# A change to a kernel

A Trainium2 kernel in Tile for eight cores. Each change is traced through the code before it is run; then its result is given, and at the end why.

## The inputs

From the reference program:

~~~python
kernel_name = 'mk_prb_d1_jaxref_r4_bb15a5'
~~~

The reference program's inputs, by name, type and shape, before any split over the cores:

~~~text
L0_attn_x: bfloat16 [2, 2048, 256]
L0_attn_w_down_q: bfloat16 [128, 256]
L0_attn_w_down_kv: bfloat16 [128, 256]
L0_attn_w_up_q: bfloat16 [1024, 128]
L0_attn_w_up_k: bfloat16 [1024, 128]
L0_attn_w_up_v: bfloat16 [1024, 128]
L0_attn_w_out: bfloat16 [256, 1024]
L0_attn_ln_scale: bfloat16 [256]
L0_attn_ln_bias: bfloat16 [256]
L0_ffn_router_w: bfloat16 [256, 16]
L0_ffn_w_gate_up: bfloat16 [16, 256, 512]
L0_ffn_w_down: bfloat16 [16, 256, 256]
~~~

## The kernel

This version passes the check below.

~~~python
import numpy as np
import concourse.bass as bass
from concourse import mybir
F32 = mybir.dt.float32
F16 = mybir.dt.float16
BF16 = mybir.dt.bfloat16
AF = mybir.ActivationFunctionType
ALU = mybir.AluOpType
AX = mybir.AxisListType
EPS = 1e-5
U32 = mybir.dt.uint32
I32 = mybir.dt.int32
def input_shard_spec():
    return {
        "L0_attn_x": ("core_a", ("core_b", "hbm"), None),
        "L0_attn_w_up_q": (("core_b", "hbm"), None),
        "L0_attn_w_up_k": (("core_b", "hbm"), None),
        "L0_attn_w_up_v": (("core_b", "hbm"), None),
    }
def _rope_tables():
    inv = (1.0 / 10000.0 ** (np.arange(0, 64, 2, dtype=np.float32) / 64)).astype(np.float32)
    t = np.arange(2048, dtype=np.float32)
    fr = np.outer(t, inv)
    cos = np.concatenate([np.cos(fr), np.cos(fr)], -1)[:, ::2]
    sin = np.concatenate([np.sin(fr), np.sin(fr)], -1)[:, ::2]
    idx = (np.arange(128) % 64) // 2
    return cos[:, idx].T.astype(np.float16), sin[:, idx].T.astype(np.float16)
def kernel(tc, ins, outs):
    nc = tc.nc
    x, out = ins["L0_attn_x"], outs[0]
    cos_np, sin_np = _rope_tables()
    cos_d = nc.inline_tensor(np.ascontiguousarray(cos_np), name="rope_cos")
    sin_d = nc.inline_tensor(np.ascontiguousarray(sin_np), name="rope_sin")
    id_d = nc.inline_tensor(np.eye(128, dtype=np.float16), name="ident16")
    tri = np.triu(np.ones((16, 16))).T.reshape(-1)
    rc_np = np.concatenate(
        [np.arange(16), 64 * np.arange(8), tri, np.arange(128), np.repeat(np.arange(32), 16)]
    ).astype(np.float16)
    rc_d = nc.inline_tensor(np.tile(rc_np, (128, 1)), name="route_const")
    up_d = nc.inline_tensor(np.triu(np.ones((128, 128)), 1).astype(np.float16), name="upper16")
    tok_d = nc.inline_tensor(
        (np.arange(128)[:, None] + 128 * np.arange(4)[None, :]).astype(np.float32), name="tok_ids"
    )
    xnd = nc.dram_tensor("xn_scratch", [512, 256], F16)
    ys = nc.dram_tensor("ys_scratch", [2048, 256], F16)
    pid_pe = nc.tensor.partition_id()
    a_pe = nc.tensor.snap((pid_pe // 4) * 4)
    from contextlib import ExitStack
    with ExitStack() as es:
        cp = es.enter_context(tc.sbuf_pool(name="const", bufs=1))
        wp = es.enter_context(tc.sbuf_pool(name="work", bufs=2))
        pb = es.enter_context(tc.sbuf_pool(name="pt", bufs=4))
        ps = es.enter_context(tc.psum_pool(name="ps", bufs=1))
        def psB(shape=(128, 512), dt=F32):
            return ps.tile(list(shape), dt, name="psR", tag="R", bufs=6)
        po = [ps.tile([128, 2, 2, 65], F32, name=f"psO{r}") for r in range(2)]
        def warm(n):
            t = psB()
            for _ in range(n):
                nc.tensor.matmul(t[:], wrm[:, 0:128], wrm[:], start=True, stop=True)
        ms = ExitStack()
        ms.enter_context(tc.manual_schedule(engines=None))
        wrm = cp.tile([128, 512], F16, name="wrm")
        nc.vector.memset(wrm[:], 0.0)
        dm = cp.tile([128, 2], F32, name="dm")
        nc.gpsimd.memset(dm[:], 1.0)
        nc.scalar.activation(dm[:, 0:1], dm[:, 1:2], AF.Sqrt)
        xo = cp.tile([128, 4, 256], BF16, name="xo")
        xov = x[0].rearrange("(g p) d -> p g d", p=128)
        for b in range(2):
            nc.sync.dma_start(out=xo[:, 2 * b : 2 * b + 2, :], in_=xov[:, 2 * b : 2 * b + 2, :])
        id16 = cp.tile([128, 128], F16, name="id16")
        nc.sync.dma_start(out=id16[:], in_=id_d[:, :])
        lnr = cp.tile([4, 128], BF16, name="lnr")
        nc.sync.dma_start(out=lnr[0:2, :], in_=ins["L0_attn_ln_scale"][:].rearrange("(h p) -> h p", p=128))
        nc.sync.dma_start(out=lnr[2:4, :], in_=ins["L0_attn_ln_bias"][:].rearrange("(h p) -> h p", p=128))
        wdn = cp.tile([128, 2, 256], BF16, name="wdn")
        nc.sync.dma_start(out=wdn[:, 1, :], in_=ins["L0_attn_w_down_kv"][:, :])
        nc.sync.dma_start(out=wdn[:, 0, :], in_=ins["L0_attn_w_down_q"][:, :])
        wup = cp.tile([128, 3, 2, 128], BF16, name="wup")
        for i, n in ((1, "k"), (0, "q"), (2, "v")):
            nc.sync.dma_start(
                out=wup[:, i, :, :], in_=ins[f"L0_attn_w_up_{n}"][:, :].rearrange("(a p) c -> p a c", p=128)
            )
        rw = cp.tile([128, 2, 16], BF16, name="rw")
        nc.scalar.dma_start(out=rw[:], in_=ins["L0_ffn_router_w"][:, :].rearrange("(k p) e -> p k e", p=128))
        rc = cp.tile([128, 920], F16, name="rc")
        nc.scalar.dma_start(out=rc[:], in_=rc_d[:, :])
        upper = cp.tile([128, 128], F16, name="upper")
        nc.scalar.dma_start(out=upper[:], in_=up_d[:, :])
        tok = cp.tile([128, 4], F32, name="tok")
        nc.scalar.dma_start(out=tok[:], in_=tok_d[:, :])
        cosT = cp.tile([128, 2048], F16, name="cosT")
        sinT = cp.tile([128, 2048], F16, name="sinT")
        nc.sync.dma_start(out=cosT[:], in_=cos_d[:, :])
        nc.sync.dma_start(out=sinT[:], in_=sin_d[:, :])
        wout = wp.tile([128, 2, 1024], BF16, name="wout", tag="wgu", bufs=4)
        nc.sync.dma_start(out=wout[:], in_=ins["L0_attn_w_out"][:, :].rearrange("(k p) e -> p k e", p=128))
        ones = cp.tile([128, 128], F16, name="ones")
        nc.gpsimd.memset(ones[:], 1.0)
        one = cp.tile([128, 128], F16, name="one")
        nc.gpsimd.memset(one[:], 0.0)
        nc.gpsimd.memset(one[0:1, :], 1.0)
        nc.gpsimd.memset(one[64:65, :], 1.0)
        NBQ = 4
        bq = [cp.tile([128, 256], F16, name=f"bq{i}") for i in range(NBQ)]
        for i in range(NBQ):
            nc.gpsimd.memset(bq[i][:], 0.0)
        va = cp.tile([128, 16, 4, 65], F16, name="va")
        nc.gpsimd.memset(va[:, :, :, 64:65], 1.0)
        warm(9)
        qg = [cp.tile([128, 128], F16, name="cq0"), cp.tile([128, 3, 128], F16, name="cq1")]
        ckv = cp.tile([128, 512], F16, name="ckv")
        cRk = cp.tile([128, 8, 512], F16, name="cRk")
        cRq0 = cp.tile([128, 8, 128], F16, name="cRq0")
        cRq1 = cp.tile([128, 8, 3, 128], F16, name="cRq1")
        ots = [cp.tile([128, 8, 2, 128], F16, name=f"ot{g}") for g in range(4)]
        recvs = [cp.tile([128, 8, 256], F16, name=f"recv{g}") for g in range(4)]
        fins = [cp.tile([128, 256], BF16, name=f"fin{g}") for g in range(4)]
        evs = [cp.tile([128, 8, 256], BF16, name=f"every{g}") for g in range(4)]
        cc = es.enter_context(
            tc.collective(replica_groups=[list(range(8))], shared_outs=[t[:] for t in [cRk, cRq0, cRq1] + recvs + evs], sems=11)
        )
        st = cp.tile([128, 4, 6], F32, name="st")
        mv = cp.tile([128, 4, 2], F32, name="mv")
        idb = cp.tile([128, 128], BF16, name="idb")
        for t in range(4):
            nc.vector.bn_stats(st[:, t, :], xo[:, t, :])
            if t == 1:
                nc.vector.tensor_copy(idb[:], id16[:])
        for t in range(4):
            nc.vector.bn_aggr(mv[:, t, :], st[:, t, :])
        rs = cp.tile([128, 2, 4], F32, name="rs")
        nc.vector.tensor_scalar(rs[:, 0, :], mv[:, :, 1], 1.0 + EPS, EPS * EPS, op0=ALU.mult, op1=ALU.add)
        nc.vector.tensor_scalar(rs[:, 1, :], mv[:, :, 1], EPS, None, op0=ALU.add)
        nc.scalar.activation(rs[:], rs[:], AF.Sqrt)
        plr = psB([128, 4], BF16)
        nc.tensor.transpose(plr[:], lnr[:], idb[0:4, 0:4])
        lnf = cp.tile([128, 4], F32, name="lnf")
        nc.vector.tensor_copy(lnf[:], plr[:])
        lnb = cp.tile([128, 2], BF16, name="lnb")
        nc.vector.tensor_copy(lnb[:], plr[:, 2:4])
        nc.vector.reciprocal(rs[:], rs[:])
        wds = cp.tile([128, 2, 2, 128], F16, name="wds")
        wdu = cp.tile([128, 2, 2, 128], BF16, name="wdu")
        cbias = cp.tile([128, 2], F32, name="cbias")
        for i in (1, 0):
            pw = psB([128, 2, 128], BF16)
            for h in range(2):
                nc.tensor.transpose(pw[:, h, :], wdn[:, i, h * 128 : h * 128 + 128], idb[:])
            nc.scalar.copy(wdu[:, i], pw[:])
        xh = cp.tile([128, 4, 256], F16, name="xh")
        base = cp.tile([128, 4, 256], F32, name="base")
        xn16 = cp.tile([128, 4, 256], F16, name="xn16")
        for t in range(4):
            nc.vector.tensor_scalar(
                xh[:, t, :], xo[:, t, :], mv[:, t, 0:1], rs[:, 0, t : t + 1], op0=ALU.subtract, op1=ALU.mult
            )
        pcs = {}
        for i in (1, 0):
            pcs[i] = psB([128, 1], F32)
            for h in range(2):
                nc.tensor.matmul(pcs[i][:], wdu[:, i, h, :], lnb[:, h : h + 1], start=h == 0, stop=h == 1)
        warm(2)
        xhT = [cp.tile([128, 512], F16, name=f"xhT{h}") for h in range(2)]
        for h in range(2):
            nc.vector.tensor_scalar(wds[:, 1, h, :], wdu[:, 1, h, :], lnf[:, h : h + 1], None, op0=ALU.mult)
        for h in range(2):
            pt = psB([128, 512], F16)
            for t in range(4):
                nc.tensor.transpose(pt[:, t * 128 : t * 128 + 128], xh[:, t, h * 128 : h * 128 + 128], id16[:])
            if h == 0:
                nc.scalar.copy(xhT[0][:], pt[:])
            else:
                nc.vector.tensor_copy(xhT[1][:], pt[:])
        for i in (1, 0):
            nc.vector.tensor_copy(cbias[:, i : i + 1], pcs[i][:])
        for h in range(2):
            nc.vector.tensor_scalar(wds[:, 0, h, :], wdu[:, 0, h, :], lnf[:, h : h + 1], None, op0=ALU.mult)
        pc = psB()
        for h in range(2):
            nc.tensor.matmul(pc[:], wds[:, 1, h, :], xhT[h][:], start=h == 0, stop=h == 1)
        nc.scalar.activation(ckv[:], pc[:], AF.Identity, bias=cbias[:, 1:2])
        cc.remote_dma_broadcast_einops(cRk[:], ckv[:], remote_sem=cc.sems[8], repeat="R p f -> S p R f")
        cc.wait_inc(cc.sems[8], 16, acquire=[cRk[:]])
        pc = psB()
        for h in range(2):
            nc.tensor.matmul(pc[:], wds[:, 0, h, :], xhT[h][:], start=h == 0, stop=h == 1)
        nc.scalar.activation(qg[0][:], pc[:, 0:128], AF.Identity, bias=cbias[:, 0:1])
        cc.remote_dma_broadcast_einops(cRq0[:], qg[0][:], remote_sem=cc.sems[9], repeat="R p f -> S p R f")
        cc.wait_inc(cc.sems[9], 16, acquire=[cRq0[:]])
        nc.scalar.activation(
            qg[1][:], pc[:, 128:512].rearrange("p (g f) -> p g f", g=3), AF.Identity, bias=cbias[:, 0:1]
        )
        cc.remote_dma_broadcast_einops(
            cRq1[:].rearrange("p r g f -> p r (g f)"),
            qg[1][:].rearrange("p g f -> p (g f)"),
            remote_sem=cc.sems[10],
            repeat="R p f -> S p R f",
        )
        cc.wait_inc(cc.sems[10], 16, acquire=[cRq1[:]])
        for t in range(4):
            nc.vector.tensor_scalar(
                xn16[:, t, :], xo[:, t, :], mv[:, t, 0:1], rs[:, 1, t : t + 1], op0=ALU.subtract, op1=ALU.mult
            )
        nc.sync.dma_start(out=xnd[:, :].rearrange("(g p) d -> p g d", p=128), in_=xn16[:])
        def base_init(t):
            nc.gpsimd.tensor_scalar(
                base[:, t, :], xo[:, t, :], mv[:, t, 0:1], rs[:, 1, t : t + 1], op0=ALU.subtract, op1=ALU.mult
            )
            nc.gpsimd.tensor_tensor(base[:, t, :], base[:, t, :], xo[:, t, :], op=ALU.add)
        wuT = cp.tile([128, 2, 2, 256], F16, name="wuT")
        wvT = cp.tile([128, 256], F16, name="wvT")
        for i in (1, 0, 2):
            pw = psB([128, 2, 128], BF16)
            for h in range(2):
                nc.tensor.transpose(pw[:, h, :], wup[:, i, h, :], idb[:])
            pwf = pw[:].rearrange("p a b -> p (a b)")
            if i == 2:
                nc.scalar.copy(wvT[:], pwf)
            else:
                sc = 0.125 if i == 0 else 1.0
                nc.scalar.activation(wuT[:, i, 0, :], pwf, AF.Copy, scale=sc)
                src = wuT[:, i, 0, :].rearrange("p (i two) -> p i two", two=2)
                dst = wuT[:, i, 1, :].rearrange("p (i two) -> p i two", two=2)
                nc.vector.tensor_scalar(dst[:, :, 0:1], src[:, :, 1:2], -1.0, None, op0=ALU.mult)
                nc.vector.tensor_copy(dst[:, :, 1:2], src[:, :, 0:1])
        qT = [cp.tile([128, 4, 4, 128], F16, name=f"qT{j}") for j in range(2)]
        kT = [cp.tile([128, 2048], F16, name=f"kT{j}") for j in range(2)]
        woT = cp.tile([128, 8, 256], BF16, name="woT")
        def rope(i, j, n, mode):
            pr = []
            for r in range(2):
                p_ = psB((128, 4, 128))
                if i == 1:
                    rhs = cRk[:, bass.ds(a_pe + n, 1), :].rearrange("p o f -> p (o f)")
                else:
                    rhs = cRq1[:, bass.ds(a_pe, 4), n - 1, :] if n else cRq0[:, bass.ds(a_pe, 4), :]
                nc.tensor.matmul(p_[:], wuT[:, i, r, j * 128 : j * 128 + 128], rhs, start=True, stop=True)
                pr.append(p_)
            if i == 1:
                dst = kT[j][:, n * 512 : n * 512 + 512].rearrange("p (c f) -> p c f", c=4)
                tabs = [t[:, n * 512 : n * 512 + 512].rearrange("p (c f) -> p c f", c=4) for t in (cosT, sinT)]
            else:
                dst = qT[j][:, n]
                tabs = [
                    t[:].rearrange("p (c g f) -> p g c f", c=4, g=4)[:, n] for t in (cosT, sinT)
                ]
            tt = [wp.tile([128, 4, 128], F16, name=f"t{r}") for r in range(2)]
            ev = [wp.tile([128, 4, 128], F16, name=f"ev{r}") for r in range(2)]
            for r in range(2):
                nc.scalar.copy(ev[r][:], pr[r][:])
            nc.vector.tensor_tensor(tt[0][:], ev[0][:], tabs[0], op=ALU.mult)
            (nc.vector if mode < 2 else nc.gpsimd).tensor_tensor(tt[1][:], ev[1][:], tabs[1], op=ALU.mult)
            (nc.vector if mode == 0 else nc.gpsimd).tensor_tensor(dst, tt[0][:], tt[1][:], op=ALU.add)
        def vproj(t2):
            pv = psB()
            for u in range(2):
                t = t2 * 2 + u
                nc.tensor.matmul(
                    pv[:, u * 256 : u * 256 + 256],
                    cRk[:, bass.ds(a_pe + t // 4, 1), (t % 4) * 128 : (t % 4) * 128 + 128].rearrange(
                        "p o f -> p (o f)"
                    ),
                    wvT[:],
                    start=True,
                    stop=True,
                )
            nc.scalar.copy(va[:, 2 * t2 : 2 * t2 + 2, :, 0:64], pv[:].rearrange("p (u h d) -> p u h d", u=2, h=4))
        def wo_t(t2):
            pw = psB([128, 2, 2, 128], BF16)
            for t in range(2):
                for h in range(2):
                    tt = 2 * t2 + t
                    nc.tensor.transpose(pw[:, t, h, :], wout[:, h, tt * 128 : tt * 128 + 128], idb[:])
            nc.scalar.copy(woT[:, 2 * t2 : 2 * t2 + 2, :], pw[:].rearrange("p t a b -> p t (a b)"))
        xnT = [cp.tile([128, 512], F16, name=f"xnT{h}") for h in range(2)]
        for h in range(2):
            pt = psB([128, 512], F16)
            for g in range(4):
                nc.tensor.transpose(pt[:, g * 128 : g * 128 + 128], xn16[:, g, h * 128 : h * 128 + 128], id16[:])
            if h == 0:
                nc.scalar.copy(xnT[0][:], pt[:])
            else:
                nc.vector.tensor_copy(xnT[1][:], pt[:])
        warm(3)
        lps = psB((128, 4, 16))
        for g in range(4):
            for h in range(2):
                nc.tensor.matmul(
                    lps[:, g, :], xnT[h][:, g * 128 : g * 128 + 128], rw[:, h, :], start=h == 0, stop=h == 1
                )
        lg = cp.tile([128, 4, 16], F32, name="lg")
        nc.vector.tensor_copy(lg[:], lps[:])
        m8 = cp.tile([128, 4, 8], F32, name="m8")
        i8 = cp.tile([128, 4, 8], U32, name="i8")
        for g in range(4):
            nc.vector.max(m8[:, g, :], lg[:, g, :])
        for g in range(4):
            nc.vector.max_index(i8[:, g, :], m8[:, g, :], lg[:, g, :])
        ix = cp.tile([128, 4, 2], F32, name="ix")
        nc.vector.tensor_copy(ix[:], i8[:, :, 0:2])
        mk = [cp.tile([128, 4, 16], F16, name=f"mk{k}") for k in range(2)]
        for k in range(2):
            nc.vector.tensor_tensor(
                mk[k][:],
                rc[:, 0:16].unsqueeze(1).to_broadcast([128, 4, 16]),
                ix[:, :, k].unsqueeze(2).to_broadcast([128, 4, 16]),
                op=ALU.is_equal,
            )
        mm = cp.tile([128, 4, 16], F16, name="mm")
        nc.vector.tensor_tensor(mm[:], mk[0][:], mk[1][:], op=ALU.add)
        pps = psB((128, 5, 16))
        for g in (4, 0, 1, 2, 3):
            for g2 in range(min(g + 1, 4)):
                nc.tensor.matmul(
                    pps[:, g, :],
                    (upper if g2 == g else ones)[:],
                    mm[:, g2, :],
                    start=g2 == 0,
                    stop=g2 == min(g, 3),
                )
        warm(2)
        tb = cp.tile([128, 16, 8], F32, name="tb")
        nc.vector.tensor_tensor(
            tb[:],
            rc[:, 16:24].unsqueeze(1).to_broadcast([128, 16, 8]),
            pps[:, 4, :].unsqueeze(2).to_broadcast([128, 16, 8]),
            op=ALU.is_lt,
        )
        nb = cp.tile([128, 16], F32, name="nb")
        nc.vector.tensor_reduce(nb[:], tb[:], axis=AX.X, op=ALU.add)
        t3 = cp.tile([128, 16, 16], F32, name="t3")
        nc.vector.tensor_tensor(
            t3[:],
            nb[:].unsqueeze(1).to_broadcast([128, 16, 16]),
            rc[:, 24:280].rearrange("p (a b) -> p a b", a=16),
            op=ALU.mult,
        )
        ce = cp.tile([128, 16], F32, name="ce")
        nc.vector.tensor_reduce(ce[:], t3[:], axis=AX.X, op=ALU.add)
        s64 = cp.tile([128, 16], F32, name="s64")
        nc.vector.tensor_tensor(s64[:], ce[:], nb[:], op=ALU.subtract)
        nc.vector.tensor_scalar(s64[:], s64[:], 64.0, None, op0=ALU.mult)
        sl_ = cp.tile([128, 4, 16], F32, name="sl_")
        nc.vector.tensor_tensor(
            sl_[:], pps[:, 0:4, :], s64[:].unsqueeze(1).to_broadcast([128, 4, 16]), op=ALU.add
        )
        rope(1, 0, 0, 0)
        idx = cp.tile([128, 2, 4], I32, name="idx")
        tp = cp.tile([128, 2, 4, 16], F32, name="tp")
        sf = cp.tile([128, 2, 4], F32, name="sf")
        for k in range(2):
            nc.vector.tensor_tensor(tp[:, k], sl_[:], mk[k][:], op=ALU.mult)
        nc.vector.tensor_reduce(sf[:], tp[:], axis=AX.X, op=ALU.add)
        nc.vector.tensor_scalar(idx[:], sf[:], 2047.0, None, op0=ALU.min)
        lohi = cp.tile([128, 2, 2, 4], I32, name="lohi")
        nc.vector.tensor_scalar(lohi[:, 0], idx[:], 127, None, op0=ALU.bitwise_and)
        nc.vector.tensor_scalar(lohi[:, 1], idx[:], 7, None, op0=ALU.logical_shift_right)
        lof = cp.tile([128, 2, 8], F16, name="lof")
        nc.vector.tensor_copy(lof[:], lohi[:].rearrange("p a k g -> p a (k g)"))
        rope(0, 0, 0, 0)
        rope(1, 0, 1, 1)
        rope(1, 0, 2, 1)
        inv = cp.tile([128, 16], I32, name="inv")
        blk = cp.tile([1, 32], I32, name="blk")
        def route_tail():
            LO = cp.tile([128, 8, 128], F16, name="LO")
            nc.vector.tensor_tensor(
                LO[:],
                rc[:, 280:408].unsqueeze(1).to_broadcast([128, 8, 128]),
                lof[:, 0, :].unsqueeze(2).to_broadcast([128, 8, 128]),
                op=ALU.is_equal,
            )
            HI = cp.tile([128, 8, 16], F16, name="HI")
            nc.vector.tensor_tensor(
                HI[:],
                rc[:, 0:16].unsqueeze(1).to_broadcast([128, 8, 16]),
                lof[:, 1, :].unsqueeze(2).to_broadcast([128, 8, 16]),
                op=ALU.is_equal,
            )
            HT = cp.tile([128, 2, 4, 16], F16, name="HT")
            nc.vector.tensor_tensor(
                HT[:],
                HI[:].rearrange("p (k g) e -> p k g e", k=2),
                tok[:].unsqueeze(1).unsqueeze(3).to_broadcast([128, 2, 4, 16]),
                op=ALU.mult,
            )
            pin = psB((128, 16))
            for i in range(8):
                nc.tensor.matmul(
                    pin[:], LO[:, i, :], HT[:].rearrange("p k g e -> p (k g) e")[:, i, :], start=i == 0, stop=i == 7
                )
            nc.vector.tensor_copy(inv[:], pin[:])
            bt = cp.tile([1, 32, 16], F32, name="bt")
            nc.vector.tensor_tensor(
                bt[:],
                ce[0:1, :].unsqueeze(1).to_broadcast([1, 32, 16]),
                rc[0:1, 408:920].rearrange("p (a b) -> p a b", a=32),
                op=ALU.is_le,
            )
            bf = cp.tile([1, 32], F32, name="bf")
            nc.vector.tensor_reduce(bf[:], bt[:], axis=AX.X, op=ALU.add)
            nc.vector.tensor_scalar(blk[:], bf[:], 15.0, None, op0=ALU.min)
        wk = cp.tile([128, 2, 4], F32, name="wk")
        def route_w():
            e2 = cp.tile([128, 4], F32, name="e2")
            nc.vector.tensor_tensor(e2[:], m8[:, :, 1], m8[:, :, 0], op=ALU.subtract)
            nc.scalar.activation(e2[:], e2[:], AF.Exp)
            sm_ = cp.tile([128, 4], F32, name="sm_")
            nc.vector.tensor_scalar(sm_[:], e2[:], 2.0, 2.0, op0=ALU.mult, op1=ALU.add)
            nc.vector.reciprocal(wk[:, 0, :], sm_[:])
            nc.vector.tensor_tensor(wk[:, 1, :], wk[:, 0, :], e2[:], op=ALU.mult)
        ygs = {}
        xsl = {}
        def ffn_g(P):
            xsl[P] = wp.tile([128, 256], F16, name="xsl", bufs=4)
            nc.gpsimd.indirect_dma_start(
                out=xsl[P][:],
                out_offset=None,
                in_=xnd[:, :],
                in_offset=bass.IndirectOffsetOnAxis(ap=inv[:, P : P + 1], axis=0),
            )
        xsT = {}
        gts = {}
        wds_ = {}
        def ffn_t(P):
            pt = psB((128, 2, 128), F16)
            for h in range(2):
                nc.tensor.transpose(pt[:, h, :], xsl[P][:, h * 128 : h * 128 + 128], id16[:])
            xsT[P] = wp.tile([128, 2, 128], F16, name="xsT", bufs=2)
            nc.scalar.copy(xsT[P][:], pt[:])
        def ffn_w(P):
            wgu = wp.tile([128, 2, 2, 512], BF16, name="wgu", tag="wgu", bufs=4)
            wdw = wp.tile([128, 2, 2, 256], BF16, name="wdw", tag="wdw", bufs=4)
            for i in range(2):
                b = 2 * P + i
                e = nc.values_load(
                    blk[0:1, b : b + 1],
                    engines=[mybir.EngineType.SP],
                    min_val=0,
                    max_val=15,
                    skip_runtime_bounds_check_because="a count of 16 flags, clamped to 15",
                )
                nc.sync.dma_start(
                    out=wgu[:, i],
                    in_=ins["L0_ffn_w_gate_up"][bass.ds(e, 1)].rearrange("o (k p) f -> p (o k) f", p=128),
                )
                nc.sync.dma_start(
                    out=wdw[:, i], in_=ins["L0_ffn_w_down"][bass.ds(e, 1)].rearrange("o (k p) f -> p (o k) f", p=128)
                )
            wds_[P] = (wgu, wdw)
        def ffn_gu(P):
            wgu = wds_[P][0]
            pg = psB((128, 4, 128))
            for i in range(2):
                for fb in range(4):
                    for h in range(2):
                        nc.tensor.matmul(
                            pg[:, fb, i * 64 : i * 64 + 64],
                            wgu[:, i, h, fb * 128 : fb * 128 + 128],
                            xsT[P][:, h, i * 64 : i * 64 + 64],
                            start=h == 0,
                            stop=h == 1,
                        )
            th = wp.tile([128, 2, 128], F32, name="th")
            nc.scalar.activation(th[:], pg[:, 0:2, :], AF.Tanh, scale=0.5)
            gu = wp.tile([128, 4, 128], F32, name="gu")
            nc.scalar.copy(gu[:], pg[:])
            v = wp.tile([128, 2, 128], F32, name="v")
            nc.gpsimd.tensor_tensor(v[:], gu[:, 0:2, :], gu[:, 2:4, :], op=ALU.mult)
            nc.gpsimd.tensor_tensor(th[:], th[:], v[:], op=ALU.mult)
            gts[P] = wp.tile([128, 2, 128], F16, name="gt", bufs=3)
            nc.gpsimd.tensor_tensor(gts[P][:], th[:], v[:], op=ALU.add)
        def ffn_d(P):
            py = psB((128, 256))
            for f in range(2):
                for i in range(2):
                    nc.tensor.matmul(
                        py[i * 64 : i * 64 + 64, :],
                        gts[P][:, f, i * 64 : i * 64 + 64],
                        wds_[P][1][:, i, f, :],
                        start=f == 0,
                        stop=f == 1,
                    )
            ysb = wp.tile([128, 256], F16, name="ysb", bufs=3)
            nc.scalar.copy(ysb[:], py[:])
            nc.sync.dma_start(out=ys[P * 128 : P * 128 + 128, :], in_=ysb[:])
        def ffn_td(i):
            if i < 16:
                ffn_t(i)
            if i >= 2:
                ffn_d(i - 2)
        def ffn_g1(P):
            ffn_gu(P)
        def ffn_comb(g):
            if not ygs:
                ygs[0] = wp.tile([128, 2, 4, 256], F16, name="yg", tag="wgu", bufs=4)
            yg = ygs[0]
            for k in range(2):
                nc.gpsimd.indirect_dma_start(
                    out=yg[:, k, g, :],
                    out_offset=None,
                    in_=ys[:, :],
                    in_offset=bass.IndirectOffsetOnAxis(ap=idx[:, k, g : g + 1], axis=0),
                )
            for k in range(2):
                yw = wp.tile([128, 256], F32, name="yw")
                nc.gpsimd.tensor_scalar(yw[:], yg[:, k, g, :], wk[:, k, g : g + 1], None, op0=ALU.mult)
                nc.gpsimd.tensor_tensor(base[:, g, :], base[:, g, :], yw[:], op=ALU.add)
        units = [(g, j, u) for g in range(4) for j in range(2) for u in range(2)]
        mps = {}
        def a_step(w, i):
            g, j, u = units[w]
            qt, n = i // 4, i % 4
            if i == 0:
                mps[w] = wp.tile([128, 2, 2, 4], F32, name="mp")
            pas = [psB(), psB()]
            for h in range(2):
                nc.tensor.matmul(
                    pas[h][:],
                    qT[j][h * 64 : h * 64 + 64, g, 2 * u + qt, :],
                    kT[j][h * 64 : h * 64 + 64, n * 512 : n * 512 + 512],
                    start=True,
                    stop=True,
                )
            for h in range(2):
                nc.vector.tensor_reduce(mps[w][:, h, qt, n : n + 1], pas[h][:], axis=AX.X, op=ALU.max)
            if i == 7:
                nm = wp.tile([128, 2, 2], F16, name="nm16")
                nc.vector.tensor_reduce(nm[:], mps[w][:], axis=AX.X, op=ALU.max, negate=True)
                for h in range(2):
                    nc.sync.dma_start(
                        out=bq[w % NBQ][h * 64 : h * 64 + 1, :].rearrange("o (p t) -> o p t", t=2), in_=nm[:, h, :]
                    )
        pts = {}
        def s_step(w, k):
            g, j, u = units[w]
            pbs = [psB((128, 2, 256)), psB((128, 2, 256))]
            for kk in range(2):
                kt = 2 * k + kk
                for h in range(2):
                    nc.tensor.matmul(
                        pbs[h][:, kk, :],
                        kT[j][h * 64 : h * 64 + 64, kt * 128 : kt * 128 + 128],
                        qT[j][h * 64 : h * 64 + 64, g, 2 * u : 2 * u + 2, :],
                        start=kk == 0,
                        stop=False,
                        skip_group_check=True,
                    )
            for h in range(2):
                nc.tensor.matmul(
                    pbs[h][:].rearrange("p k (t f) -> p k t f", t=2),
                    one[h * 64 : h * 64 + 64, :],
                    bq[w % NBQ][h * 64 : h * 64 + 64, :]
                    .rearrange("k (p t) -> k t p", t=2)
                    .unsqueeze(1)
                    .to_broadcast([64, 2, 2, 128]),
                    start=False,
                    stop=True,
                    skip_group_check=True,
                )
            pT = pb.tile([128, 2, 2, 256], F16, name="pT")
            for h in range(2):
                nc.scalar.activation(pT[:, h], pbs[h][:], AF.Exp)
            pts[w, k] = pT
        ons = {}
        NU = len(units)
        def av_step(w, k):
            g, j, u = units[w]
            for h in range(2):
                for kk in range(2):
                    kt = 2 * k + kk
                    for qt in range(2):
                        for r in range(2):
                            nc.tensor.matmul(
                                po[r][:, h, qt, :],
                                pts[w, k][r * 64 : r * 64 + 64, h, kk, qt * 128 : qt * 128 + 128],
                                va[r * 64 : r * 64 + 64, kt, 2 * j + h, :],
                                start=kt == 0 and qt == 0 and h == 0,
                                stop=kt == 15,
                                skip_group_check=True,
                            )
            if k == 7:
                lo = wp.tile([128, 2, 2, 65], F32, name="lo")
                nc.scalar.copy(lo[:], po[0][:])
                sm = wp.tile([128, 2, 2, 65], F32, name="sm")
                nc.vector.tensor_tensor(sm[:], lo[:], po[1][:], op=ALU.add)
                rz = wp.tile([128, 2, 2], F32, name="rz")
                nc.vector.reciprocal(rz[:], sm[:, :, :, 64])
                on = wp.tile([128, 2, 2, 64], F16, name="on")
                (nc.vector if w == NU - 1 else nc.gpsimd).tensor_tensor(
                    on[:].rearrange("p t h d -> p h t d"),
                    sm[:, :, :, 0:64],
                    rz[:].unsqueeze(3).to_broadcast([128, 2, 2, 64]),
                    op=ALU.mult,
                )
                ons[w] = on
        def ot_step(w):
            g, j, u = units[w]
            pt_ = psB((128, 2, 128), F16)
            for qt in range(2):
                nc.tensor.transpose(pt_[:, qt, :], ons[w][:, qt, :, :].rearrange("p h d -> p (h d)"), id16[:])
            dst = [ots[g][:, 4 * rep + 2 * u : 4 * rep + 2 * u + 2, j, :] for rep in range(2)]
            nc.vector.tensor_copy(dst[0], pt_[:])
            if w == NU - 1:
                nc.scalar.copy(dst[1], pt_[:])
            else:
                nc.gpsimd.tensor_copy(dst[1], dst[0])
        out_view = out.rearrange("a (c g p) d -> g p (a c) d", g=4, p=128)
        def exchange(g):
            cc.remote_dma_broadcast_einops(
                recvs[g][:],
                ots[g][:].rearrange("p s a b -> p s (a b)"),
                remote_sem=cc.sems[2 * g],
                rearrange="R p S f -> S p R f",
            )
            cc.wait_inc(cc.sems[2 * g], 16, acquire=[recvs[g][:]])
        def finish(g):
            pf = psB((128, 256), F32)
            for r in range(4):
                for j in range(2):
                    nc.tensor.matmul(
                        pf[:],
                        recvs[g][:, bass.ds(a_pe + r, 1), j * 128 : j * 128 + 128].rearrange("p o f -> p (o f)"),
                        woT[:, r * 2 + j, :],
                        start=r == 0 and j == 0,
                        stop=r == 3 and j == 1,
                    )
            nc.vector.tensor_tensor(fins[g][:], pf[:], base[:, g, :], op=ALU.add)
            cc.remote_dma_broadcast_einops(
                evs[g][:], fins[g][:], remote_sem=cc.sems[2 * g + 1], repeat="R p f -> S p R f"
            )
            cc.wait_inc(cc.sems[2 * g + 1], 16, acquire=[evs[g][:]])
        def store(g):
            for hf in range(2):
                (nc.scalar if hf and g == 3 else nc.sync).dma_start(
                    out=out_view[g][:, 4 * hf : 4 * hf + 4, :], in_=evs[g][:, 4 * hf : 4 * hf + 4, :]
                )
        NS = 8 * NU
        LEAD, LAG = 11, 2
        filler = {}
        def at(t, f, *args):
            filler.setdefault(t, []).append(lambda: f(*args))
        at(0, rope, 1, 0, 3, 1)
        at(1, route_tail)
        at(12, route_w)
        for n in range(4):
            at(2 * n + 3, rope, 1, 1, n, 1)
        at(11, rope, 0, 1, 0, 1)
        for t2 in range(8):
            at(2 + 2 * (t2 // 2), vproj, t2)
        TF = [7, 9, 12, 16] + [22 + 7 * i for i in range(14)]
        for P in range(16):
            at(max((TF[P - 1] + 3 if P else TF[0]) - 7, 3), ffn_g, P)
            at(3 if P < 3 else TF[P - 2] + 1, ffn_w, P)
        for i in range(17):
            if i > 0:
                at(TF[i], ffn_g1, i - 1)
            at(TF[i] + 3, ffn_td, i + 1)
        at(TF[0], ffn_td, 0)
        for g in range(4):
            at(20 + 5 * g, base_init, g)
            at(TF[16] + 7 + 4 * g, ffn_comb, g)
            at(110 + 2 * g, wo_t, g)
        for g in range(1, 4):
            for j in range(2):
                at(TF[4 * g + 2 * j - 1], rope, 0, j, g, 2)
        FIN = {(15, 2): 0, (15, 4): 1, (15, 6): 2}
        STO = {(15, 5): 0, (15, 7): 1}
        ms.close()
        with tc.manual_schedule(engines={mybir.EngineType.PE, mybir.EngineType.Pool}):
            for t in range(NS + LEAD + LAG):
                s = t - LEAD
                if t < NS:
                    a_step(t // 8, t % 8)
                if s >= LAG:
                    w, k = divmod(s - LAG, 8)
                    if k == 1:
                        av_step(w, 0)
                    if k != 0:
                        av_step(w, k)
                if 0 <= s < NS:
                    s_step(s // 8, s % 8)
                for f in filler.get(t, ()):
                    f()
                if s >= LAG:
                    if k == 3 and w > 0:
                        ot_step(w - 1)
                        if w % 4 == 0:
                            exchange(w // 4 - 1)
                    if (w, k) in FIN:
                        finish(FIN[w, k])
                    if (w, k) in STO:
                        store(STO[w, k])
            store(2)
            ot_step(NU - 1)
            exchange(3)
            finish(3)
            store(3)
~~~

## The check

Each version is built for the chip and then run in the instruction-level simulator with its race detector on. The run must end, and the outputs must be finite and agree with the reference within bounds. A version can fail by a data race, a semaphore race, a deadlock, NaN or inf, wrong values, a read of memory that it has not written, or a refusal by the build. The simulator fills memory that was never written with NaN and refuses most reads of bytes that still belong to an earlier tile. Tile gives a tile its slot at its first write; tiles of one tag take their slots in the order in which the code first writes them, while other ready work may be reordered; a deadlock over slots is found when the kernel is built. The race detector takes semaphore waits and drains, with what follows from them, as order. Queue order serves between TensorE's matmuls and transposes, except in the row-tile case below; on another engine it does not order a compute instruction's write after an earlier compute instruction's read, whatever the distance. It also counts as data races, when nothing orders them, two engines on one PSUM bank and 32-partition quadrant, reads included; two matmuls from different row tiles of one tiling mode into one bank and quadrant; and two Pool instructions in which different Q7 cores both read or both write the same 16 partitions, the cores being counted from each operand's start partition. A wait on an engine's compute instruction covers its earlier compute instructions. Most reads of SBUF or PSUM bytes last written under another tensor's name are refused, padding included.

## Change 1, to the kernel above

~~~diff
--- before.py
+++ after.py
@@ -34,7 +34,7 @@
     id_d = nc.inline_tensor(np.eye(128, dtype=np.float16), name="ident16")
     tri = np.triu(np.ones((16, 16))).T.reshape(-1)
     rc_np = np.concatenate(
-        [np.arange(16), 64 * np.arange(8), tri, np.arange(128), np.repeat(np.arange(32), 16)]
+        [np.arange(16), 64 * np.arange(8), tri, np.arange(128)]
     ).astype(np.float16)
     rc_d = nc.inline_tensor(np.tile(rc_np, (128, 1)), name="route_const")
     up_d = nc.inline_tensor(np.triu(np.ones((128, 128)), 1).astype(np.float16), name="upper16")
@@ -65,15 +65,15 @@
         dm = cp.tile([128, 2], F32, name="dm")
         nc.gpsimd.memset(dm[:], 1.0)
         nc.scalar.activation(dm[:, 0:1], dm[:, 1:2], AF.Sqrt)
+        id16 = cp.tile([128, 128], F16, name="id16")
+        nc.scalar.dma_start(out=id16[:], in_=id_d[:, :])
+        lnr = cp.tile([4, 128], BF16, name="lnr")
+        nc.scalar.dma_start(out=lnr[0:2, :], in_=ins["L0_attn_ln_scale"][:].rearrange("(h p) -> h p", p=128))
+        nc.scalar.dma_start(out=lnr[2:4, :], in_=ins["L0_attn_ln_bias"][:].rearrange("(h p) -> h p", p=128))
         xo = cp.tile([128, 4, 256], BF16, name="xo")
         xov = x[0].rearrange("(g p) d -> p g d", p=128)
         for b in range(2):
             nc.sync.dma_start(out=xo[:, 2 * b : 2 * b + 2, :], in_=xov[:, 2 * b : 2 * b + 2, :])
-        id16 = cp.tile([128, 128], F16, name="id16")
-        nc.sync.dma_start(out=id16[:], in_=id_d[:, :])
-        lnr = cp.tile([4, 128], BF16, name="lnr")
-        nc.sync.dma_start(out=lnr[0:2, :], in_=ins["L0_attn_ln_scale"][:].rearrange("(h p) -> h p", p=128))
-        nc.sync.dma_start(out=lnr[2:4, :], in_=ins["L0_attn_ln_bias"][:].rearrange("(h p) -> h p", p=128))
         wdn = cp.tile([128, 2, 256], BF16, name="wdn")
         nc.sync.dma_start(out=wdn[:, 1, :], in_=ins["L0_attn_w_down_kv"][:, :])
         nc.sync.dma_start(out=wdn[:, 0, :], in_=ins["L0_attn_w_down_q"][:, :])
@@ -84,18 +84,18 @@
             )
         rw = cp.tile([128, 2, 16], BF16, name="rw")
         nc.scalar.dma_start(out=rw[:], in_=ins["L0_ffn_router_w"][:, :].rearrange("(k p) e -> p k e", p=128))
-        rc = cp.tile([128, 920], F16, name="rc")
-        nc.scalar.dma_start(out=rc[:], in_=rc_d[:, :])
+        wout = wp.tile([128, 2, 1024], BF16, name="wout", tag="wgu", bufs=4)
+        nc.sync.dma_start(out=wout[:], in_=ins["L0_attn_w_out"][:, :].rearrange("(k p) e -> p k e", p=128))
+        rc = cp.tile([128, 408], F16, name="rc")
+        nc.sync.dma_start(out=rc[:], in_=rc_d[:, :])
         upper = cp.tile([128, 128], F16, name="upper")
-        nc.scalar.dma_start(out=upper[:], in_=up_d[:, :])
+        nc.sync.dma_start(out=upper[:], in_=up_d[:, :])
         tok = cp.tile([128, 4], F32, name="tok")
-        nc.scalar.dma_start(out=tok[:], in_=tok_d[:, :])
+        nc.sync.dma_start(out=tok[:], in_=tok_d[:, :])
         cosT = cp.tile([128, 2048], F16, name="cosT")
         sinT = cp.tile([128, 2048], F16, name="sinT")
         nc.sync.dma_start(out=cosT[:], in_=cos_d[:, :])
         nc.sync.dma_start(out=sinT[:], in_=sin_d[:, :])
-        wout = wp.tile([128, 2, 1024], BF16, name="wout", tag="wgu", bufs=4)
-        nc.sync.dma_start(out=wout[:], in_=ins["L0_attn_w_out"][:, :].rearrange("(k p) e -> p k e", p=128))
         ones = cp.tile([128, 128], F16, name="ones")
         nc.gpsimd.memset(ones[:], 1.0)
         one = cp.tile([128, 128], F16, name="one")
@@ -126,8 +126,7 @@
         idb = cp.tile([128, 128], BF16, name="idb")
         for t in range(4):
             nc.vector.bn_stats(st[:, t, :], xo[:, t, :])
-            if t == 1:
-                nc.vector.tensor_copy(idb[:], id16[:])
+        nc.gpsimd.tensor_copy(idb[:], id16[:])
         for t in range(4):
             nc.vector.bn_aggr(mv[:, t, :], st[:, t, :])
         rs = cp.tile([128, 2, 4], F32, name="rs")
@@ -153,7 +152,7 @@
         base = cp.tile([128, 4, 256], F32, name="base")
         xn16 = cp.tile([128, 4, 256], F16, name="xn16")
         for t in range(4):
-            nc.vector.tensor_scalar(
+            (nc.gpsimd if t == 3 else nc.vector).tensor_scalar(
                 xh[:, t, :], xo[:, t, :], mv[:, t, 0:1], rs[:, 0, t : t + 1], op0=ALU.subtract, op1=ALU.mult
             )
         pcs = {}
@@ -320,50 +319,51 @@
                     start=g2 == 0,
                     stop=g2 == min(g, 3),
                 )
-        warm(2)
-        tb = cp.tile([128, 16, 8], F32, name="tb")
-        nc.vector.tensor_tensor(
-            tb[:],
-            rc[:, 16:24].unsqueeze(1).to_broadcast([128, 16, 8]),
-            pps[:, 4, :].unsqueeze(2).to_broadcast([128, 16, 8]),
-            op=ALU.is_lt,
-        )
-        nb = cp.tile([128, 16], F32, name="nb")
-        nc.vector.tensor_reduce(nb[:], tb[:], axis=AX.X, op=ALU.add)
-        t3 = cp.tile([128, 16, 16], F32, name="t3")
-        nc.vector.tensor_tensor(
-            t3[:],
-            nb[:].unsqueeze(1).to_broadcast([128, 16, 16]),
-            rc[:, 24:280].rearrange("p (a b) -> p a b", a=16),
-            op=ALU.mult,
-        )
+        for t2 in range(4):
+            wo_t(t2)
+        rope(1, 0, 0, 0)
+        rope(0, 0, 0, 0)
         ce = cp.tile([128, 16], F32, name="ce")
-        nc.vector.tensor_reduce(ce[:], t3[:], axis=AX.X, op=ALU.add)
-        s64 = cp.tile([128, 16], F32, name="s64")
-        nc.vector.tensor_tensor(s64[:], ce[:], nb[:], op=ALU.subtract)
-        nc.vector.tensor_scalar(s64[:], s64[:], 64.0, None, op0=ALU.mult)
+        idx = cp.tile([128, 2, 4], I32, name="idx")
+        lof = cp.tile([128, 2, 8], F16, name="lof")
         sl_ = cp.tile([128, 4, 16], F32, name="sl_")
-        nc.vector.tensor_tensor(
-            sl_[:], pps[:, 0:4, :], s64[:].unsqueeze(1).to_broadcast([128, 4, 16]), op=ALU.add
-        )
-        rope(1, 0, 0, 0)
-        idx = cp.tile([128, 2, 4], I32, name="idx")
-        tp = cp.tile([128, 2, 4, 16], F32, name="tp")
-        sf = cp.tile([128, 2, 4], F32, name="sf")
-        for k in range(2):
-            nc.vector.tensor_tensor(tp[:, k], sl_[:], mk[k][:], op=ALU.mult)
-        nc.vector.tensor_reduce(sf[:], tp[:], axis=AX.X, op=ALU.add)
-        nc.vector.tensor_scalar(idx[:], sf[:], 2047.0, None, op0=ALU.min)
-        lohi = cp.tile([128, 2, 2, 4], I32, name="lohi")
-        nc.vector.tensor_scalar(lohi[:, 0], idx[:], 127, None, op0=ALU.bitwise_and)
-        nc.vector.tensor_scalar(lohi[:, 1], idx[:], 7, None, op0=ALU.logical_shift_right)
-        lof = cp.tile([128, 2, 8], F16, name="lof")
-        nc.vector.tensor_copy(lof[:], lohi[:].rearrange("p a k g -> p a (k g)"))
-        rope(0, 0, 0, 0)
-        rope(1, 0, 1, 1)
-        rope(1, 0, 2, 1)
+        def route_cnt():
+            tb = cp.tile([128, 16, 8], F32, name="tb")
+            nc.vector.tensor_tensor(
+                tb[:],
+                rc[:, 16:24].unsqueeze(1).to_broadcast([128, 16, 8]),
+                pps[:, 4, :].unsqueeze(2).to_broadcast([128, 16, 8]),
+                op=ALU.is_lt,
+            )
+            nb = cp.tile([128, 16], F32, name="nb")
+            nc.vector.tensor_reduce(nb[:], tb[:], axis=AX.X, op=ALU.add)
+            t3 = cp.tile([128, 16, 16], F32, name="t3")
+            nc.vector.tensor_tensor(
+                t3[:],
+                nb[:].unsqueeze(1).to_broadcast([128, 16, 16]),
+                rc[:, 24:280].rearrange("p (a b) -> p a b", a=16),
+                op=ALU.mult,
+            )
+            nc.vector.tensor_reduce(ce[:], t3[:], axis=AX.X, op=ALU.add)
+            s64 = cp.tile([128, 16], F32, name="s64")
+            nc.vector.tensor_tensor(s64[:], ce[:], nb[:], op=ALU.subtract)
+            nc.vector.tensor_scalar(s64[:], s64[:], 64.0, None, op0=ALU.mult)
+            nc.vector.tensor_tensor(
+                sl_[:], pps[:, 0:4, :], s64[:].unsqueeze(1).to_broadcast([128, 4, 16]), op=ALU.add
+            )
+        def route_idx():
+            tp = cp.tile([128, 2, 4, 16], F32, name="tp")
+            sf = cp.tile([128, 2, 4], F32, name="sf")
+            for k in range(2):
+                nc.vector.tensor_tensor(tp[:, k], sl_[:], mk[k][:], op=ALU.mult)
+            nc.vector.tensor_reduce(sf[:], tp[:], axis=AX.X, op=ALU.add)
+            nc.vector.tensor_scalar(idx[:], sf[:], 2047.0, None, op0=ALU.min)
+            lohi = cp.tile([128, 2, 2, 4], I32, name="lohi")
+            nc.vector.tensor_scalar(lohi[:, 0], idx[:], 127, None, op0=ALU.bitwise_and)
+            nc.vector.tensor_scalar(lohi[:, 1], idx[:], 7, None, op0=ALU.logical_shift_right)
+            nc.vector.tensor_copy(lof[:], lohi[:].rearrange("p a k g -> p a (k g)"))
         inv = cp.tile([128, 16], I32, name="inv")
-        blk = cp.tile([1, 32], I32, name="blk")
+        blk = cp.tile([32, 1], I32, name="blk")
         def route_tail():
             LO = cp.tile([128, 8, 128], F16, name="LO")
             nc.vector.tensor_tensor(
@@ -392,14 +392,10 @@
                     pin[:], LO[:, i, :], HT[:].rearrange("p k g e -> p (k g) e")[:, i, :], start=i == 0, stop=i == 7
                 )
             nc.vector.tensor_copy(inv[:], pin[:])
-            bt = cp.tile([1, 32, 16], F32, name="bt")
-            nc.vector.tensor_tensor(
-                bt[:],
-                ce[0:1, :].unsqueeze(1).to_broadcast([1, 32, 16]),
-                rc[0:1, 408:920].rearrange("p (a b) -> p a b", a=32),
-                op=ALU.is_le,
-            )
-            bf = cp.tile([1, 32], F32, name="bf")
+        def route_blk():
+            bt = cp.tile([32, 16], F32, name="bt")
+            nc.vector.tensor_scalar(bt[:], ce[0:32, :], tok[0:32, 0:1], None, op0=ALU.is_le)
+            bf = cp.tile([32, 1], F32, name="bf")
             nc.vector.tensor_reduce(bf[:], bt[:], axis=AX.X, op=ALU.add)
             nc.vector.tensor_scalar(blk[:], bf[:], 15.0, None, op0=ALU.min)
         wk = cp.tile([128, 2, 4], F32, name="wk")
@@ -436,7 +432,7 @@
             for i in range(2):
                 b = 2 * P + i
                 e = nc.values_load(
-                    blk[0:1, b : b + 1],
+                    blk[b : b + 1, 0:1],
                     engines=[mybir.EngineType.SP],
                     min_val=0,
                     max_val=15,
@@ -512,7 +508,7 @@
         mps = {}
         def a_step(w, i):
             g, j, u = units[w]
-            qt, n = i // 4, i % 4
+            qt, n = (i % 2, i // 2) if w == 0 else (i // 4, i % 4)
             if i == 0:
                 mps[w] = wp.tile([128, 2, 2, 4], F32, name="mp")
             pas = [psB(), psB()]
@@ -642,18 +638,22 @@
         filler = {}
         def at(t, f, *args):
             filler.setdefault(t, []).append(lambda: f(*args))
-        at(0, rope, 1, 0, 3, 1)
-        at(1, route_tail)
-        at(12, route_w)
+        for n in range(1, 4):
+            at(2 * n - 2, rope, 1, 0, n, 1)
+        at(1, route_cnt)
+        at(3, route_idx)
+        at(5, route_blk)
+        at(6, route_tail)
+        at(13, route_w)
         for n in range(4):
-            at(2 * n + 3, rope, 1, 1, n, 1)
-        at(11, rope, 0, 1, 0, 1)
+            at(2 * n + 5, rope, 1, 1, n, 2 if n else 1)
+        at(12, rope, 0, 1, 0, 1)
         for t2 in range(8):
-            at(2 + 2 * (t2 // 2), vproj, t2)
-        TF = [7, 9, 12, 16] + [22 + 7 * i for i in range(14)]
+            at(4 + 2 * (t2 // 2), vproj, t2)
+        TF = [10, 13, 16, 19] + [22 + 7 * i for i in range(14)]
         for P in range(16):
-            at(max((TF[P - 1] + 3 if P else TF[0]) - 7, 3), ffn_g, P)
-            at(3 if P < 3 else TF[P - 2] + 1, ffn_w, P)
+            at(max((TF[P - 1] + 3 if P else TF[0]) - 7, 6), ffn_g, P)
+            at(6 if P < 3 else TF[P - 2] + 1, ffn_w, P)
         for i in range(17):
             if i > 0:
                 at(TF[i], ffn_g1, i - 1)
@@ -662,7 +662,6 @@
         for g in range(4):
             at(20 + 5 * g, base_init, g)
             at(TF[16] + 7 + 4 * g, ffn_comb, g)
-            at(110 + 2 * g, wo_t, g)
         for g in range(1, 4):
             for j in range(2):
                 at(TF[4 * g + 2 * j - 1], rope, 0, j, g, 2)
~~~

### Trace

1. The diff in order.
 - `rc_np` loses its last 512 values and `rc` goes from 920 to 408 columns.
 - `id16` and `lnr` loads move to the ACT queue. `rc`, `upper` and `tok` loads move to SP. The `wout` load moves earlier.
 - The `idb` cast moves to Pool, and `xh` for t == 3 moves to Pool.
 - `warm(2)` after `pps` goes. `wo_t` moves from t = 110..116 into the prelude, with two ropes after it.
 - Counting and index code becomes `route_cnt` and `route_idx`, called at t = 1 and 3. `pps` (tag R, 6 slots) therefore lives longer.
 - `blk` becomes [32, 1], made by `route_blk`, and is loaded as `blk[b : b + 1, 0:1]`.
 - For w == 0, `a_step` walks qt fastest.
 - The filler times and TF change.

2. Constants: 16 + 8 + 256 + 128 = 408. The readers use 0:16, 16:24, 24:280 and 280:408. The one reader of 408:920, the old `bt`, is gone. No access runs out of bounds.

3. Does the new `bt` keep its values? Formerly element (a, e) was `ce[0, e] <= a`. Now partition a compares `ce[a, e]` with `tok[a, 0]`. `tok_d` is partition + 128*column in F32, so column 0 holds 0..31 on partitions 0..31. For `ce` to be equal on all partitions, `pps[:, 4, :]` must be. With g = 4, g2 runs 0..3 and never equals g, so the stationary operand is always `ones`, and every row holds the full count. `tb`, `nb`, `t3` and `ce` follow from it and from `rc`, tiled alike on every row. The reduce gives one count per partition, the minimum is 15, and `blk[b, 0]` equals the old `blk[0, b]`. The values agree.

4. Operands of `route_blk`: DVE, SBUF, F32 with an F32 [32, 1] pointer scalar; both inputs start at partition 0, and the output `bt` is SBUF. Legal. `blk` is written at partitions 0..31 before any load. The load takes one I32 element at partition b, up to 31. Is that start legal for the register load? It is not an engine tensor operand with a row of lanes; the element is 4-byte aligned. The Trainium skill does not say more of register loads, and no printed line restricts the partition. A small residual risk stays.

5. Does the long life of `pps` exhaust tag R? After it come four `wo_t` tiles, two ropes of two tiles, a_step(0,0) with two, rope(1,0,1) with two and a_step(0,1) with two, before `route_cnt` reads `pps` at t = 1: fourteen tiles over six slots. A strict ring would make the sixth tile wait for `pps`. The prelude holds all engines in order, and if its ropes also precede `route_cnt` on DVE, a ring would lock. The passing code tests this: `wout` shares tag "wgu" with 4 slots, its last reader was at t = 116, and all sixteen `wgu` tiles were allocated by t = 86. With PE in program order a ring would have locked at `wgu` for P = 3. Slots are therefore taken as they become free, and `pps` merely leaves five.

6. Are five enough? The tiles of `wo_t` are released by ACT copies, those of rope by the two `ev` copies, and those of `a_step` by the DVE maxima. None of these waits on a later PE tile. Two for rope plus two for `a_step` plus `pps` make five at most per stretch. `pps` then goes after `tb` and `sl_`, whose inputs (`rc`, `pps`) are already complete. No cycle. Two engines do not meet in one bank through different tiles, since live tiles have banks of their own.

7. The w = 0 order: i = 0,1 use n = 0; i = 2,3 n = 1; i = 4,5 n = 2; i = 6,7 n = 3. `rope(1,0,0,0)` and `rope(0,0,0,0)` are traced in the prelude; n = 1, 2, 3 at t = 0, 2, 4, after that step's `a_step` and before i = 2, 4, 6. All eight (qt, n) cells of `mps[0]` are filled before the i == 7 reduce. `s_step` begins at t = 11.
 - `kT[1]` is built at t = 5, 7, 9, 11 and `qT[1]` at 12; w = 2 first needs them at t = 16.
 - `vproj` is done at t = 10; `av_step` begins at t = 14.

8. Routing order: `route_cnt` 1, `route_idx` 3, `route_blk` 5, `route_tail` 6. At t = 6 `route_tail` was registered before `ffn_g` (P = 0, 1) and `ffn_w` (P = 0..2), so `inv` and `blk` have their writers first. `ce`, `idx`, `lof` and `sl_` are allocated in the enclosing scope and written in the helpers. `wk` at 13 precedes `ffn_comb` at 113.

9. FFN slots with TF = 10, 13, 16, 19, 22, 29...
 - `xsT` (2): ffn_t(0) at 10, ffn_t(1) at 13 before gu(0) at 13; ffn_t(2) at 16 takes the slot gu(0) freed; ffn_t(3) at 19 follows gu(1) at 16; ffn_t(4) at 22 follows gu(2) at 19. Exactly two suffice.
 - `wdw` (4): P = 4 at 17 after d(0) at 16; P = 5 at 20 after d(1) at 19; P = 6 at 23 after d(2) at 22.
 - `wgu` (4): `wout` is now freed in the prelude; P = 4 at 17 after gu(0) at 13.
 - `xsl` (4): P = 4 at 15 after ffn_t(0) at 10.
 - `gt` (3): gu(2) at 19, d(0) already at 16. The last: gu(15) at TF[16] = 106, d(15) at 109, then `yg` from 113. No wait points forward.

10. `wo_t` in the prelude: `woT`, `wout` and `idb` are all defined above, and `wout` and `idb` are written first; `finish` reads `woT` at the end. The transposes write BF16 pairs of 128 columns, unit step and even, the case the Trainium skill gives on its PSUM page as landing right.

11. Pool additions: the `idb` cast reads `id16` and writes SBUF, no PSUM; its DMA writer is traced before it, its readers (`plr`) after. `xh` t = 3 is a two-operation tensor_scalar with F32 pointer scalars, the form `base_init` already gives Pool. Mode 2 for `rope(1,1,n)` only shifts the sin product to Pool; it reads `ev`, an SBUF copy, not PSUM. All start at partition 0, so each core meets its own 16 partitions. Cross-engine dependencies come from the tracker.

12. Moved loads: SP and ACT loads have no slot wait in the prelude except the fresh `wout` slot; ACT's Sqrt needs only the `dm` memset. Ordering between queues is by completion semaphore. SBUF use shrinks by about 1 KiB in `rc`.

13. Weighing: no certain fault was met. The riskiest new access is the late read of `pps` over fourteen later tiles of tag R, closed by the free-slot behaviour that `wout` in "wgu" demonstrates. Next is the register load at a nonzero partition, which nothing printed forbids. The forecast is a pass.

Verdict before the run: it passes the check (chance of passing: 84 in 100).

### Result

The version passed the check.

## Why change 1 passed

A near version read memory that it had not written, or went out of bounds:

~~~text
concourse.bass_interp.WorkerFailure: Worker process crashed during simulation: 1 (exit code 1), 2 (exit code 1), 3 (exit code 1), 4 (exit code 1), 5 (exit code 1), 6 (exit code 1), 7 (exit code 1), 8 (exit code 1)
Worker 1 raised RuntimeError: Attempt to read data for sbuf tensor blk_427 (id: 92) accessed memory that's uninitialized
(The other workers' errors are in this exception's `raised`, and on stderr.)
~~~

From that version to this one:

~~~diff
--- before.py
+++ after.py
@@ -653,6 +653,6 @@
         TF = [10, 13, 16, 19] + [22 + 7 * i for i in range(14)]
         for P in range(16):
-            at(max((TF[P - 1] + 3 if P else TF[0]) - 7, 3), ffn_g, P)
-            at(3 if P < 3 else TF[P - 2] + 1, ffn_w, P)
+            at(max((TF[P - 1] + 3 if P else TF[0]) - 7, 6), ffn_g, P)
+            at(6 if P < 3 else TF[P - 2] + 1, ffn_w, P)
         for i in range(17):
             if i > 0:
~~~

The fragile place is the order of first trace between the writer of `blk` and its loads. This change moves `blk`'s computation out of `route_tail` into `route_blk`, registered by `at(5, route_blk)`, while `nc.values_load(blk[b : b + 1, 0:1], ...)` sits in `ffn_w`. Tile builds a dependency only on accesses already traced, so a load traced before the write has no writer to wait for.

Here `at(6 if P < 3 else TF[P - 2] + 1, ffn_w, P)` puts the first loads at t = 6, one step after `route_blk`. `ffn_g` has a floor of 6 as well. At t = 6 the filler list holds `route_tail` first, because its `at` call comes earlier, so `inv` is written before `indirect_dma_start` reads it.

The near version differs only in those two lines: it has 3 in both places. At t = 3 the loads of P = 0..2 are traced before t = 5, and the simulator stopped on exactly that tensor: `blk_427 ... accessed memory that's uninitialized`. By the same lines its `ffn_g` for P = 0 would come at t = 3, before `inv` is written at 6; the message does not name `inv`.

The rule comes from the message and the code's order of calls. The pass also shows the load from partitions 1 to 31 accepted.

On a chip. No chip run of this version is shown, and a pass in the simulator leaves that open.

The trace in hindsight. The forecast was right. Step 8 decided it: `route_blk` at 5 and `route_tail` at 6, registered ahead of `ffn_g` and `ffn_w`, put the writers first. Step 13 ranked the late read of `pps` as riskiest; the near run shows the real edge was step 8's order.

Step 5's count holds: four `wo_t`, four from the two prelude ropes, two from `a_step` at t = 0, two from `rope(1, 0, 1, 1)` and two from `a_step` at t = 1 make fourteen; its inference "A strict ring would make the sixth tile wait" concerns a build not run.

False in part: step 6 gives the inputs of `tb` and `sl_` as `rc` and `pps`, already complete. `sl_` also reads `s64`, which `route_cnt` itself makes from `tb` by way of `nb` and `ce`, all with `nc.vector`; that chain needs no later tile of tag R, so the step's conclusion stands.

The doubt left in step 4 about a register load at a nonzero partition is settled for build and simulator.

To carry over. When a computation is split into helpers placed by time step, check for each buffer that the writer's step, or its place in the same step's list, precedes the first reader's, including register loads and indirect offsets.
